# A change to a kernel

A Trainium2 kernel in raw Bass for eight cores. Each change is traced through the code before it is run; then its result is given, and at the end why.

## The inputs

From the reference program:

~~~python
kernel_name = 'mk_decoder_preln_d1_seqx_r8_e34ec3'
~~~

The reference program's inputs, by name, type and shape, before any split over the cores:

~~~text
x: float32 [16, 128, 256]
ctx_512: float32 [16, 128, 64]
L0_attn_W_qkv: float32 [256, 3072]
L0_attn_W_out: float32 [2048, 256]
L0_attn_s: float32 [1, 8, 4]
L0_xattn_Wq: float32 [2048, 256]
L0_xattn_w_kc_q: float32 [16, 128, 192]
L0_xattn_w_kc_kv: float32 [16, 128, 64]
L0_xattn_W_qr: float32 [16, 192, 64]
L0_xattn_W_kr: float32 [16, 64, 64]
L0_xattn_Wo: float32 [256, 2048]
L0_ffn_router_w: float32 [8, 256]
L0_ffn_norm_w: float32 [256]
L0_ffn_gate_w: float32 [8, 256, 128]
L0_ffn_up_w: float32 [8, 256, 128]
L0_ffn_down_w: float32 [8, 128, 256]
~~~

## The kernel

This version passes the check below. Parts that the changes do not touch are left out, as marked.

~~~python
import numpy as np
import concourse.bass as bass
from concourse import mybir
from contextlib import ExitStack
F32 = mybir.dt.float32
F32R = mybir.dt.float32r
I32 = mybir.dt.int32
ALU = mybir.AluOpType
ACT = mybir.ActivationFunctionType
AX = mybir.AxisListType
NCORES = 8
BATCHES = 16
NB = BATCHES // NCORES
P = 128
D = 256
DC = D // P
HD = 64
# ... lines 18 to 20 left out
SU, CU = 4, 2
SELF = NB * SU
UNITS = SELF + NB * CU
NSTAGE = 3
ROOT_MAGIC = 0x5f3759df
ALSO_TIMES = [HD ** -0.5, -1.0, 0.5]
RSTEPS = 8
WARM = (14, 10)
PROJ = ["k", "q0", "q1", "q2", "q3", "v"]
ROPED = ["k", "q0", "q1", "q2", "q3"]
NPROJ, NROPE = len(PROJ), len(ROPED)
# ... lines 32 to 39 stand in the diff
def self_inputs(n):
    b, u = divmod(n, SU)
    own = lambda *what: [(b, w) for w in what]
# ... lines 43 to 50 stand in the diff
BANKS = [("proj", 0, s) for s in range(3)]
MID = {2: [("b", 0)], 5: [("at", 1)], 6: [("a", 1)], 7: [("a", 3)], 8: [("n", 0)], 9: [("n", 2)]}
EARLY = {5: [("a", 0)], 6: [("at", 3)]}
LATE = {0: [("g", 0)], 1: [("g", 1)], 3: [("b", 1)], 4: [("at", 0)], 5: [("at", 2)], 6: [("a", 2)],
        7: [("cq", 0), ("cq", 1)], 8: [("n", 1)]}
for _n in range(10):
    _made, _, _turned = self_inputs(_n)
    _qk = [(_w, _b) for _b, _w in _turned] + ([("ln", 1)] if _n == 0 else [])
    _weights = [("p0", _n - 2), ("p1", _n - 2)] if _n >= 2 else []
    TURNS += _weights + _qk if _n == 3 else _qk + _weights
    TURNS += {5: [("kv", 0)], 7: [("ln", 2)], 8: [("kv", 1)]}.get(_n, [])
    _banks = [("proj", _b, PROJ.index(_w)) for _b, _w in _made]
    BANKS += _banks[:1] + MID.get(_n, []) + EARLY.get(_n, []) + _banks[1:] + LATE.get(_n, [])
TURNS += [("p0", 8), ("p1", 8), ("ln", 3), ("p0", 9), ("p1", 9), ("p0", 10), ("p1", 10), ("p0", 11), ("p1", 11),
          ("h", 0), ("h", 1), ("h", 2), ("h", 3)]
BANKS += [("n", 3), ("cq", 3), ("gate", 0), ("up", 0), ("gate", 2), ("up", 2)]
def decoder_layer(nc, x, ctx, wqkv, wout, sink, wqr_t, wkr_t, wkcq_t, wq, wkckv, wo_t, router, norm_w,
                  experts, ident, mask, rope, rope_c, tri, out):
    with ExitStack() as stack:
        def sb(name, shape, dt=F32):
            return stack.enter_context(nc.sbuf_tensor(name, shape, dt))
        def sem(name):
            return stack.enter_context(nc.semaphore(name))
# ... lines 74 to 77 left out
        stage = [sb(f"stage{i}", [P, 1024]) for i in range(NSTAGE)]
        big_w = [sb(f"big_w_{x}", [P, 6144], F32R) for x in ("hi", "lo")]
        wqkv_sb = [w[:].rearrange("p (s c n) -> p s c n", s=NPROJ, c=DC) for w in big_w]
# ... lines 81 to 85 left out
        wkr_sb = sb("wkr_sb", [P, 8, 2 * HD])
        wkckv_sb = over("wkckv_sb", [P, 16, HD], F32, "wkr_sb", 0)
        wkcq_sb = sb("wkcq_sb", [96, 2, 16, P])
        wo_sb = over("wo_sb", [P, 16, D], F32, "wkcq_sb", 0)
# ... lines 90 to 99 left out
        rope_c_sb = sb("rope_c_sb", [P, 2, HD])
        router_sb = sb("router_sb", [P, DC, 8])
        norm_sb = sb("norm_sb", [P, DC])
        router_f = sb("router_f", [P, DC, 8])
        router_w = [sb(f"router_w_{x}", [P, DC, 8], F32R) for x in ("hi", "lo")]
        tri_sb = sb("tri_sb", [P, 8, 8])
# ... lines 106 to 109 left out
        xn_whole = sb("xn_whole", [P, DC, P])
        xn_tf = [over(f"xn_tf{i}", [P, DC, P], F32, f"xn_t{i}_hi", 0) for i in range(2)]
# ... lines 112 to 119 left out
        k_t = [sb(f"k_t{i}", [P, SU, P]) for i in range(2)]
        v_n = [sb(f"v_n{i}", [P, 8, HD]) for i in range(2)]
        ctx_sb = sb("ctx_sb", [P, NB, HD])
        ctx_cos = sb("ctx_cos", [P, NB, HD])
        latents = sb("latents", [P, NB, 2, HD])
        roped = [sb(f"roped{i}", [P, 8, 4, 16]) for i in range(3)]
        fold_b = [over("fold_b0", [P, 512], F32, "xn", 0), over("fold_b1", [P, 512], F32, "roped1", 0)]
        rot = [sb(f"rot{i}", [P, 2, 8, 2, 16]) for i in range(2)]
# ... lines 128 to 134 left out
        flat_probs = [r[:].rearrange("p a b -> p (a b)")[:, 0:1024] for r in rows]
        gate_t = [flat_probs[i][:, 0:512] for i in range(2)]
        gate_s = [flat_probs[i][:, 512:1024] for i in range(2)]
        hidden = [flat_probs[2][:, i * 512:(i + 1) * 512] for i in range(2)]
        up_w = [flat_probs[3][:, i * 512:(i + 1) * 512] for i in range(2)]
# ... lines 140 to 150 left out
        ld_x, ld_const, ld_ident, ld_ctx = sem("ld_x"), sem("ld_const"), sem("ld_ident"), sem("ld_ctx")
        ld_rope = sem("ld_rope")
        ld_stage = [sem(f"ld_stage{i}") for i in range(NSTAGE)]
        ld_early = [sem(f"ld_early{i}") for i in range(NPROJ - NSTAGE)]
        ld_wkcq = [sem(f"ld_wkcq{v}") for v in range(2)]
        ld_wq = [sem(f"ld_wq{half}") for half in range(2)]
        ld_wqr, ld_wkr, ld_wo, ld_wkckv = [sem(f"ld_{x}") for x in ("wqr", "wkr", "wo", "wkckv")]
        ld_ffn = sem("ld_ffn")
        stored = sem("stored")
        w_hi, qkv_lo, qkv_lo_pool, wout_lo, expert_lo = [
# ... lines 161 to 167 stand in the diff
        zeroed = sem("zeroed")
        sink_ready = sem("sink_ready")
        scored, peaked, exped = sem("scored"), sem("peaked"), sem("exped")
        inv_ready, normed, last_normed = [sem(x) for x in ("inv_ready", "normed", "last_normed")]
        p_turned, p_t0_ready, p_t1_ready = sem("p_turned"), sem("p_t0_ready"), sem("p_t1_ready")
        pv_done, o_hi, o_ready, o_used = sem("pv_done"), sem("o_hi"), sem("o_ready"), sem("o_used")
        g_done, g_out, b_done, b_out = sem("fold_g_done"), sem("fold_g_out"), sem("fold_b_done"), sem("fold_b_out")
        at_done, at_out = sem("fold_at_done"), sem("fold_at_out")
        a_done, a_out = sem("fold_a_done"), sem("fold_a_out")
        n_done, n_hi, n_out = sem("fold_n_done"), sem("fold_n_hi"), sem("fold_n_out")
        kv_part, kv_copied, kv_turned, kv_ready = [sem(f"kv_{x}") for x in ("part", "copied", "turned", "ready")]
        cq_done, cq_ready = sem("cq_done"), sem("cq_ready")
        rw_ready, logit_done, logit_read = sem("rw_ready"), sem("logit_done"), sem("logit_read")
        r_step, r_arg_ready, r_exped, r_ready = sem("r_step"), sem("r_arg_ready"), sem("r_exped"), sem("r_ready")
        gate_done, up_done, up_read = sem("gate_done"), sem("up_done"), sem("up_read")
        gate_tanh, silu_ready, gates_weighed = sem("gate_tanh"), sem("silu_ready"), sem("gates_weighed")
        hidden_first, hidden_ready = sem("hidden_first"), sem("hidden_ready")
        h_turned, h_t_hi, h_t_ready = sem("h_turned"), sem("h_t_hi"), sem("h_t_ready")
        down_done, y_added = sem("down_done"), sem("y_added")
        def flat(t):
# ... lines 188 to 194 stand in the diff
                return [flat(w)[:, (k - SPLIT_OUT) * 1024:(k - SPLIT_OUT + 1) * 1024] for w in wout_sb]
            k = k if k < SPLIT_OUT else EXPERT_ORDER[k - SPLIT_FFN]
            return [w[:, k * 1024:(k + 1) * 1024] for w in big_w]
        def split_lo(k):
            if k < SPLIT_OUT:
                return (qkv_lo_pool, POOL_SPLITS.index(k) + 1) if k in POOL_SPLITS else \
                    (qkv_lo, VECTOR_SPLITS.index(k) + 1)
            return (wout_lo, k - SPLIT_OUT + 1) if k < SPLIT_FFN else (expert_lo, k - SPLIT_FFN + 1)
        def turn_bank(*item):
            return turn_ps[TURNS.index(item) % 2]
        def proj_bank(*item):
            return proj_ps[BANKS.index(item) % 2]
        def wait_turn_bank(pe, *item):
            i = TURNS.index(item) - 2
# ... lines 209 to 211 left out
            if kind == "ln":
                pe.wait_ge(xn_t_ready, which + 1)
            elif kind == "k":
                pe.wait_ge(k_ready, which + 1)
            elif kind[0] == "q":
                pe.wait_ge(q_ready, SU * which + int(kind[1]) + 1)
# ... lines 218 to 225 left out
        def wait_proj_bank(pe, *item):
            i = BANKS.index(item) - 2
# ... lines 228 to 232 left out
            elif kind == "proj":
                pe.wait_ge(rot_done, NROPE * BANKS[i][1] + which + 1)
            else:
                free = {"g": g_out, "b": b_out, "at": at_out, "a": a_out, "n": n_out, "cq": cq_ready,
# ... lines 237 to 248 left out
        def norm_bank(k):
            return turn_bank("ln", k)[:, 0:D] if k < 2 * NB else y_ps[:, D:2 * D]
        def queries_of(n):
            return q_t[n % 2]
        def last_of_batch(n):
            return n in (SU - 1, SELF - 1, SELF + CU - 1, UNITS - 1)
# ... lines 255 to 261 left out
            return n + 1 if halves_of(n) == 1 else UNITS - CU + 2 * (n - UNITS + CU) + half + 1
        def heads_in(n, half):
            return slice(0, 8) if halves_of(n) == 1 else slice(4 * half, 4 * half + 4)
        def batch_of(n):
            return n // SU if n < SELF else (n - SELF) // CU
        def nothing():
            pass
        block = stack.enter_context(nc.Block())
        @block.sync
        def _(sp):
# ... lines 272 to 278 stand in the diff
            def load_expert(i):
                load_chunk(SPLIT_FFN + i, experts[:, EXPERT_ORDER[i]])
            sp.dma_start(X[:], x.rearrange("b s d -> s b d")).then_inc(ld_x, 16)
            sp.dma_start(ident_sb[:], ident).then_inc(ld_ident, 16)
            load_chunk(0, wqkv[:, 0])
            sp.dma_start(rope_sb[:], rope).then_inc(ld_rope, 16)
            load_chunk(1, wqkv[:, 1])
            sp.dma_start(mask_sb[:], mask).then_inc(ld_const, 16)
            sp.dma_start(sink_sb[:], sink.partition_broadcast(P)).then_inc(ld_const, 16)
            load_chunk(2, wqkv[:, 2])
            for k in range(3, NPROJ):
                load_chunk(k, wqkv[:, k])
            sp.dma_start(wqr_sb[:], wqr_t).then_inc(ld_wqr, 16)
            sp.dma_start(wkcq_sb[:, :, 0:8], wkcq_t[:, :, 0:8]).then_inc(ld_wkcq[0], 16)
            for k in range(3):
                load_chunk(SPLIT_OUT + k, wout[:, k])
            sp.dma_start(wkcq_sb[:, :, 8:16], wkcq_t[:, :, 8:16]).then_inc(ld_wkcq[1], 16)
            sp.dma_start(ctx_sb[:], ctx.rearrange("b l d -> l b d")).then_inc(ld_ctx, 16)
            sp.dma_start(rope_c_sb[:], rope_c).then_inc(ld_ctx, 16)
            sp.dma_start(wkr_sb[:], wkr_t).then_inc(ld_wkr, 16)
            for dst, src in ((router_sb, router), (norm_sb, norm_w), (tri_sb, tri)):
                sp.dma_start(dst[:], src).then_inc(ld_ffn, 16)
            sp.wait_ge(projected, NPROJ + PROJ.index("q0") + 1)
            sp.dma_start(wq_sb[:, 0:8], wq[:, 0:8]).then_inc(ld_wq[0], 16)
            load_chunk(SPLIT_OUT + 3, wout[:, 3])
            sp.wait_ge(g_done, 2)
            sp.dma_start(wo_sb[:], wo_t).then_inc(ld_wo, 16)
            load_expert(0)
            sp.wait_ge(projected, NPROJ + PROJ.index("q2") + 1)
            sp.dma_start(wq_sb[:, 8:16], wq[:, 8:16]).then_inc(ld_wq[1], 16)
            load_expert(1)
            sp.wait_ge(b_done, 2)
            sp.dma_start(wkckv_sb[:], wkckv).then_inc(ld_wkckv, 16)
            for i in range(2, 6):
                load_expert(i)
            for b in range(NB):
                sp.wait_ge(y_added, b + 1)
                sp.dma_start(out[b], X[:, b, :]).then_inc(stored, 16)
            sp.wait_ge(stored, 16 * NB)
        @block.tensor
        def _(pe):
            def turn(dst, src):
                return nc.tensor.transpose(dst, src, ident_sb[:])
            def accumulate(ps, pairs, start, stop, left_lo, between=nothing, right_lo=None):
                for i, (left, right) in enumerate(pairs):
                    nc.tensor.matmul(ps, left[0], right[0], start=start and i == 0, stop=False)
                    if right_lo is None:
                        nc.tensor.matmul(ps, left[0], right[1], start=False, stop=False)
                if right_lo is not None:
                    pe.wait_ge(*right_lo)
# ... lines 329 to 335 left out
            def turn_norm(k):
                pe.wait_ge(xn_ready, k + 1)
                if k < 2 * NB:
                    wait_turn_bank(pe, "ln", k)
                else:
                    pe.wait_ge(x_added, k - NB + 1)
                ps = norm_bank(k)
                for c in range(DC):
                    last = turn(ps[:, c * P:(c + 1) * P], xn[k % 2][:, c * P:(c + 1) * P])
                last.then_inc(ln_turned, 1)
# ... lines 346 to 353 stand in the diff
                    for c in range(DC):
                        last = nc.tensor.matmul(proj_bank("proj", b, seq)[:], xn_whole[:, c, :], chunk[:, c, :],
# ... lines 356 to 370 stand in the diff
                ps = turn_bank(what, b)
                src = roped[ROPE_BUF[what]][:].rearrange("p a b c -> p (a b c)")
                for m in range(4):
                    last = turn(ps[:, m * P:(m + 1) * P], src[:, m * P:(m + 1) * P])
                last.then_inc(qk_turned, 1)
            def scores(n):
                b, u = batch_of(n), n % SU if n < SELF else 0
                if n < SELF:
                    pe.wait_ge(q_ready, n + 1)
                    if u == 0:
# ... lines 381 to 414 left out
            def weigh_values(n):
# ... lines 416 to 419 left out
                for j in range(2):
                    values = (v_n[n // SU][:, 2 * (n % SU) + j, :] if n < SELF else latents[:, batch_of(n), 0, :])
# ... lines 422 to 424 left out
            def project_out(n):
                w = n % SU if n < SELF else (n - SELF) % CU
                weights = wout_sb if n < SELF else fold_n
                if n < SU:
# ... lines 429 to 432 left out
                if first_of_batch(n) and n:
                    pe.wait_ge(x_added, n // SU if n < SELF else NB + (n - SELF) // CU)
# ... lines 435 to 442 left out
            def fold_queries(v):
                wait_proj_bank(pe, "g", v)
                pe.wait_ge(ld_wqr, 16)
                pe.wait_ge(ld_wkcq[v], 16)
                for m in range(4):
                    for c in range(2):
                        for j in range(2):
                            h = head(4 * v + m, j)
                            last = nc.tensor.matmul(proj_bank("g", v)[j * HD:(j + 1) * HD, m * P:(m + 1) * P],
                                                    wqr_sb[:, c, h, :], wkcq_sb[:, c, h, :],
                                                    start=(c == 0), stop=(c == 1))
                last.then_inc(g_done, 1)
            def fold_keys(v):
                wait_proj_bank(pe, "b", v)
                pe.wait_ge(g_out, v + 1)
                pe.wait_ge(ld_wkr, 16)
                for m in range(4):
                    last = nc.tensor.matmul(proj_bank("b", v)[:, m * P:(m + 1) * P], fold_g[v][:, m * P:(m + 1) * P],
                                            wkr_sb[:, 4 * v + m, :], start=True, stop=True)
                last.then_inc(b_done, 1)
            def fold_inputs(t):
                wait_proj_bank(pe, "at", t)
                pe.wait_ge(b_out, t // 2 + 1)
                pe.wait_ge(ld_wq[t // 2], 16)
                for i in range(2):
                    for j in range(2):
                        cols = slice(((2 * t + i) % 4) * P + j * HD, ((2 * t + i) % 4) * P + (j + 1) * HD)
                        last = nc.tensor.matmul(proj_bank("at", t)[j * HD:(j + 1) * HD, i * D:(i + 1) * D],
# ... lines 471 to 491 left out
            def latent_queries(i):
                b, u = divmod(i, CU)
                if u == 0:
                    pe.wait_ge(xn_t_ready, NB + b + 1)
# ... lines 496 to 500 left out
                for m in range(4):
                    for c in range(DC):
                        last = nc.tensor.matmul(latent_query_bank(i)[:, m * P:(m + 1) * P],
                                                fold_a[:, c, 4 * u + m, :], xn_tf[b][:, c, :],
# ... lines 505 to 510 left out
            fill = {"g": fold_queries, "b": fold_keys, "at": fold_inputs, "a": turn_inputs, "n": fold_outputs,
                    "cq": latent_queries}
            def logits(b):
                pe.wait_ge(xn_t_ready, 2 * NB + b + 1)
                pe.wait_ge(rw_ready, 4)
                accumulate(y_ps[:, 0:8],
                           [([t[:, c, :] for t in xn_t[b]], [w[:, c, :] for w in router_w]) for c in range(DC)],
                           True, True, (xn_t_ready, 2 * NB + b + 1)).then_inc(logit_done, 1)
            def experts_gate(b, half):
                i, cols = 2 * b + half, slice(half * 512, (half + 1) * 512)
# ... lines 521 to 527 stand in the diff
                else:
                    pe.wait_ge(silu_ready, i - 1)
                accumulate(gate_bank(i)[:],
                           [([t[:, c, :] for t in xn_t[b]], [w[:, c, cols] for w in gate_sb]) for c in range(DC)],
                           True, True, (xn_t_ready, 2 * NB + b + 1)).then_inc(gate_done, 1)
            def experts_up(b, half):
                i, cols = 2 * b + half, slice(half * 512, (half + 1) * 512)
                if i == 0:
                    pe.wait_ge(expert_lo, 6)
                if half == 0:
# ... lines 538 to 542 left out
                accumulate(up_bank(i)[:],
                           [([t[:, c, :] for t in xn_t[b]], [w[:, c, cols] for w in up_sb]) for c in range(DC)],
                           True, True, (xn_t_ready, 2 * NB + b + 1)).then_inc(up_done, 1)
# ... lines 546 to 572 left out
            project(0, "q0")
            turn_qk(0, "k")
            project(0, "q1")
            turn_qk(0, "q0")
            for n in range(10):
# ... lines 578 to 589 left out
                if n >= 2:
                    turn_weights(n - 2, MID.get(n, ()) if n < 9 else ())
# ... lines 592 to 609 left out
                for piece, i in LATE.get(n, ()):
# ... lines 611 to 654 left out
        def _(dve):
# ... lines 656 to 662 left out
            def inverse_root(dst, width):
                var, half, guess, fix = [r[:, 0:width] for r in root]
                nc.vector.tensor_scalar(half, var, -0.5, None, ALU.mult)
                yield from then(nc.vector.tensor_scalar(guess.bitcast(I32), var.bitcast(I32), -0.5,
                                                        float(ROOT_MAGIC), ALU.mult, ALU.add))
                for i in range(3):
# ... lines 669 to 673 left out
                    yield from then(nc.vector.scalar_tensor_tensor(
                        out=dst if i == 2 else guess, in0=fix, scalar=1.5, in1=guess, op0=ALU.add, op1=ALU.mult))
            def statistics(k, b):
                nc.vector.bn_stats(ln_st[:, k, :], X[:, b, :]).then_inc(stats, 1)
            def center_tokens(k, b, scale=None):
                if k >= 2:
                    dve.wait_ge(ln_turned, k - 1)
# ... lines 681 to 687 left out
            def first_norms():
# ... lines 689 to 696 left out
                yield from then(nc.vector.tensor_scalar(root[0][:], ln_mv[:, 0:NB, 1], LN_EPS, None, ALU.add))
                yield from inverse_root(ln_rs[0][:, :, 0], NB)
                also(0, slice(0, NB))
            def residual_and_norm(i):
                b, part = i % NB, 1 + i // NB
                k = NB + i
                dve.wait_ge(o_used, (SU * (i + 1)) if i < NB else SELF + CU * (i - NB + 1))
                nc.vector.tensor_tensor(X[:, b, :], y_ps[:, 0:D], X[:, b, :], ALU.add).then_inc(x_added, 1)
# ... lines 705 to 712 left out
                own, rms = root[0][:, 0:1], root[0][:, 1:2]
                yield from then(nc.vector.tensor_scalar(own, ln_mv[:, k, 1:2], LN_EPS, None, ALU.add))
                if part == 2:
                    yield from then(nc.vector.reciprocal(rms, own))
                    nc.vector.tensor_scalar(ln_square[:, b:b + 1], rms, 2.0, None, ALU.mult)
                    yield from then(nc.vector.tensor_scalar(rms, rms, ln_mv[:, k, 1:2], RMS_EPS, ALU.mult, ALU.add))
# ... lines 719 to 730 left out
            def steps_of(chain, count):
                return [lambda: next(chain, None)] * count
            def low_half(dst, whole, hi):
                return nc.vector.tensor_tensor(dst, whole, hi.bitcast(F32), ALU.subtract)
            def split(k):
                dve.wait_ge(w_hi, k + 1)
                hi, lo = split_place(k)
                low_half(lo, landing(k)[0], hi).then_inc(split_lo(k)[0], 1)
            def take_tokens(k, hi_too=False):
                hi, lo = xn_t[k % 2]
# ... lines 741 to 747 stand in the diff
                i = b * NROPE + r
                src = proj_bank("proj", b, seq)[:].rearrange("p (h t a d) -> p h t a d", t=2, a=2, d=16)[:, :, :, 0, :]
                dve.wait_ge(plain_out, i + 1)
                if i >= 2:
                    dve.wait_ge(roped_done, i - 1)
                for x in range(2):
                    last = nc.vector.scalar_tensor_tensor(
# ... lines 755 to 766 stand in the diff
                elif not scaled_here(1, b):
                    dve.wait_ge(scale_ready, b + 2)
                for half in range(2):
                    dve.wait_ge(scored, 2 * n + half + 1)
                    nc.vector.memset(gate_keeper[:, 2 * buf + half:2 * buf + half + 1], 0.0)
                    for i in range(4):
                        h = 4 * half + i
                        last = nc.vector.tensor_tensor_reduce(
                            out=rows[buf][:, h, 1:P + 1], in0=score_ps[half][:, i * P:(i + 1) * P],
                            in1=(mask_sb if masked else no_mask)[:],
                            scale=-1.0 if masked or scaled_here(1, b) else ln_also[1][:, b:b + 1],
                            scalar=rows[buf][:, h, P + 1:P + 2] if masked else -MASKED,
                            op0=ALU.add, op1=ALU.min, accum_out=neg_peak[:, buf, h:h + 1])
# ... lines 780 to 803 left out
            def take_heads(n):
                dve.wait_ge(o_hi, n + 1)
                hi, lo = head_out[n % 2]
                low_half(flat(lo), pv_ps[:], flat(hi)).then_inc(o_ready, 1)
            def fold_b_out(v):
                dve.wait_ge(b_done, v + 1)
                if v == 0:
                    dve.wait_ge(ln_turned, NB)
                else:
                    dve.wait_ge(qk_turned, NROPE + ROPED.index("q0") + 1)
# ... lines 814 to 819 left out
            def fold_n_out(t):
                dve.wait_ge(n_hi, t + 1)
                hi, lo = [flat(w)[:, t * 512:(t + 1) * 512] for w in fold_n]
                low_half(lo, proj_bank("n", t)[:], hi).then_inc(n_out, 1)
            def router_weights():
                dve.wait_ge(ld_ffn, 16 * 3)
                for c in range(DC):
                    nc.vector.tensor_scalar(router_f[:, c, :], router_sb[:, c, :], norm_sb[:, c:c + 1], None,
# ... lines 828 to 832 left out
            def router(b):
# ... lines 834 to 846 left out
                own = r_log[:, :, None].to_broadcast([P, 8, 8])
                nc.vector.tensor_tensor(r_gt[:], other, own, ALU.is_gt)
                yield from step(nc.vector.tensor_tensor(r_eq[:], other, own, ALU.is_equal))
                yield from step(nc.vector.tensor_tensor(r_eq[:], r_eq[:], tri_sb[:], ALU.mult))
                yield from step(nc.vector.tensor_tensor(r_gt[:], r_gt[:], r_eq[:], ALU.add))
# ... lines 852 to 864 left out
            def gate_silu(b, half):
# ... lines 866 to 869 left out
                nc.vector.scalar_tensor_tensor(out=gate_s[half], in0=gate_t[half], scalar=1.0,
                                               in1=gate_bank(i)[:], op0=ALU.add, op1=ALU.mult)\
# ... lines 872 to 886 left out
                nc.vector.tensor_tensor(by_expert, by_expert, r_cw[1][:, 4:8][:, :, None].to_broadcast([P, 4, P]),
                                        ALU.mult).then_inc(gates_weighed, 1)
            def take_hidden(b, half):
                dve.wait_ge(h_t_hi, 2 * b + half + 1)
                hi, lo = hidden_t[half]
                low_half(flat(lo), turn_bank("h", 2 * b + half)[:], flat(hi)).then_inc(h_t_ready, 1)
            def expert_residual(b):
                dve.wait_ge(down_done, 2 * b + 2)
                nc.vector.tensor_tensor(X[:, b, :], (pv_ps, y_ps)[b][:, 0:D], X[:, b, :], ALU.add)\
                    .then_inc(y_added, 1)
# ... lines 897 to 917 stand in the diff
                    inverse_sums(n - 1)
                if n == 3:
                    take_heads(0)
                if n == 0:
                    take_tokens(1)
                if n >= 2 and n not in (3, 7, 9):
                    take_weights(n - 2)
                for b, what in rotated:
                    rotate(b, what)
                if n == 3:
# ... lines 928 to 931 left out
                for piece, i in MID.get(n, []) + EARLY.get(n, []):
                    if piece in fold_out and n not in (7, 9):
                        fold_out[piece](i)
                for piece, i in LATE.get(n, []):
# ... lines 936 to 946 left out
            norm_2, router_0 = residual_and_norm(2), router(0)
            inverse_sums(10)
            peaks(11, [nothing] * 4 + [lambda: inverse_sums(10, 1)] + steps_of(norm_2, 3))
            weave(norm_2, nothing, lambda: inverse_sums(11), lambda: take_weights(10, both=True),
                  lambda: inverse_sums(11, 1), normalise_last, lambda: take_tokens(4, hi_too=True),
# ... lines 952 to 954 left out
            weave(residual_and_norm(3), *[nothing] * 6, lambda: gate_silu(0, 1), nothing, lambda: take_tokens(5))
            take_hidden(0, 0)
            weave(router(1))
# ... lines 958 to 965 left out
            take_hidden(1, 1)
            expert_residual(1)
        @block.scalar
        def _(act):
            def split(k):
                place, loaded = landing(k)
                act.wait_ge(*loaded)
                if k >= SPLIT_FFN:
                    act.wait_ge(projected, NB * NPROJ)
# ... lines 975 to 982 stand in the diff
                        .then_inc(xn_t_hi, 1)
            def take_plain(b, what):
                seq = PROJ.index(what)
                act.wait_ge(projected, b * NPROJ + seq + 1)
                act.wait_ge(scale_ready, 1)
                ps = proj_bank("proj", b, seq)
                scale = proj_scale(b, what)
                if what == "v":
                    nc.scalar.activation(v_n[b][:].rearrange("p a b -> p (a b)"), ps[:], ACT.Copy, scale=scale)\
                        .then_inc(v_out, 1)
                    return
                if b * NROPE + ROPE_BEFORE[what] >= 0:
                    act.wait_ge(qk_turned, b * NROPE + ROPE_BEFORE[what] + 1)
                dst = roped[ROPE_BUF[what]][:].rearrange("p h (t a) d -> p h t a d", a=2)[:, :, :, 1, :]
                src = ps[:].rearrange("p (h t a d) -> p h t a d", t=2, a=2, d=16)[:, :, :, 1, :]
                nc.scalar.activation(dst, src, ACT.Copy, scale=scale).then_inc(plain_out, 1)
            def take_qk(b, what):
                act.wait_ge(qk_turned, b * NROPE + ROPED.index(what) + 1)
                ps = turn_bank(what, b)
                if what == "k":
                    nc.scalar.activation(flat(k_t[b]), ps[:], ACT.Copy).then_inc(k_ready, 1)
                else:
                    n = b * SU + int(what[1])
                    if n >= 2:
                        act.wait_ge(scored, 2 * n - 2)
                    nc.scalar.activation(flat(q_t[n % 2]), ps[:], ACT.Copy).then_inc(q_ready, 1)
            def take_latents(b):
                act.wait_ge(kv_turned, b + 1)
                act.wait_ge(scored, 2 * SU * (b + 1))
                nc.scalar.activation(k_t[b][:, 0, :], turn_bank("kv", b)[:, 0:P], ACT.Copy).then_inc(kv_ready, 1)
            def take_latent_queries(i):
                act.wait_ge(cq_done, i + 1)
                act.wait_ge(scored, 2 * (SELF + i) - 2)
                nc.scalar.activation(flat(queries_of(SELF + i)), latent_query_bank(i)[:], ACT.Copy)\
# ... lines 1017 to 1030 left out
            def take_weights(n, both=False):
                if n:
                    act.wait_ge(pv_done, n)
                if both:
                    act.wait_ge(p_turned, 2 * n + 1)
                    nc.scalar.activation(probs_t[0][:], turn_bank("p0", n)[:], ACT.Copy).then_inc(p_t0_ready, 1)
                act.wait_ge(p_turned, 2 * n + 2)
                nc.scalar.activation(probs_t[1][:], turn_bank("p1", n)[:], ACT.Copy).then_inc(p_t1_ready, 1)
            def take_heads(n):
# ... lines 1040 to 1042 left out
                nc.scalar.activation(flat(head_out[n % 2][0]), pv_ps[:], ACT.Copy).then_inc(o_hi, 1)
            def fold_g_out(v):
                act.wait_ge(g_done, v + 1)
                nc.scalar.activation(fold_g[v][:], proj_bank("g", v)[:], ACT.Copy).then_inc(g_out, 1)
            def fold_at_out(t):
# ... lines 1048 to 1052 left out
                nc.scalar.activation(fold_at[t % 2][:], proj_bank("at", t)[:], ACT.Copy).then_inc(at_out, 1)
            def fold_a_out(t):
                act.wait_ge(a_done, t + 1)
                nc.scalar.activation(fold_a[:, :, 2 * t:2 * t + 2, :],
                                     proj_bank("a", t)[:].rearrange("p (c i k) -> p c i k", c=DC, i=2), ACT.Copy)\
                    .then_inc(a_out, 1)
            def fold_n_out(t):
                act.wait_ge(n_done, t + 1)
                act.wait_ge(o_used, SU + t // 2 + 1)
                nc.scalar.activation(flat(fold_n[0])[:, t * 512:(t + 1) * 512], proj_bank("n", t)[:], ACT.Copy)\
# ... lines 1063 to 1073 left out
            def scale_up(b, half):
# ... lines 1075 to 1081 left out
                for e in range(4):
                    cols = slice(e * P, (e + 1) * P)
                    last = nc.scalar.activation(up_w[half][:, cols], up_bank(i)[:, cols], ACT.Copy,
                                                scale=r_cw[b][:, 4 * half + e:4 * half + e + 1])
                last.then_inc(up_read, 1)
            def take_hidden(b, half):
                i = 2 * b + half
                act.wait_ge(h_turned, i + 1)
                if b:
                    act.wait_ge(down_done, i - 1)
# ... lines 1092 to 1099 stand in the diff
            split(1)
            take_plain(0, "q0")
            take_qk(0, "k")
            split(2)
# ... lines 1104 to 1116 stand in the diff
                        take_plain(b, what)
                    for piece, i in MID.get(n, ()):
                        if piece == "at":
                            fold_at_out(i)
                    if n >= 2 and n not in (3, 7, 9):
                        take_weights(n - 2)
                    if n == 9:
                        take_heads(7)
                        fold_n_out(2)
                    if n == 7:
                        take_latent_queries(1)
                    for piece, i in EARLY.get(n, ()):
                        if piece == "at":
# ... lines 1130 to 1132 left out
                if n == 0:
                    take_tokens(1)
# ... lines 1135 to 1138 left out
                if n == 7:
                    take_tokens(2)
# ... lines 1141 to 1148 left out
                for piece, i in (MID.get(n, []) if n == SELF else []) + LATE.get(n, []):
                    if piece in fold_out:
                        fold_out[piece](i)
                if n in OUT_STEP:
                    split(SPLIT_OUT + OUT_STEP[n])
                for i in EXPERT_STEP.get(n, ()):
                    split(SPLIT_FFN + i)
            take_weights(8, both=True)
            take_tokens(3)
# ... lines 1158 to 1160 left out
            split(SPLIT_FFN + 4)
            take_latent_queries(2)
            split(SPLIT_FFN + 5)
# ... lines 1164 to 1173 left out
            take_tokens(5)
# ... lines 1175 to 1184 left out
        def _(pool):
# ... lines 1186 to 1195 left out
            def add_rotated(b, what):
                i = b * NROPE + ROPED.index(what)
                pool.wait_ge(rot_done, i + 1)
                dst = roped[ROPE_BUF[what]][:].rearrange("p h (t a) d -> p h t a d", a=2)[:, :, :, 0, :]
                for t in range(2):
                    last = nc.gpsimd.tensor_tensor(dst[:, :, t, :], rot[i % 2][:, 0, :, t, :],
                                                   rot[i % 2][:, 1, :, 1 - t, :], ALU.add)
                last.then_inc(roped_done, 1)
            def split(k):
                pool.wait_ge(w_hi, k + 1)
                if k >= SPLIT_FFN and EXPERT_ORDER[k - SPLIT_FFN] < 4:
                    pool.wait_ge(at_done, 4)
                hi, lo = split_place(k)
                nc.gpsimd.tensor_tensor(lo, landing(k)[0], hi.bitcast(F32), ALU.subtract)\
                    .then_inc(split_lo(k)[0], 1)
            def place_sinks(u):
# ... lines 1212 to 1218 stand in the diff
            def gate_times_up(half):
                pool.wait_ge(silu_ready, half + 1)
                pool.wait_ge(up_read, half + 1)
                nc.gpsimd.tensor_tensor(hidden[half], gate_s[half], up_w[half], ALU.mult).then_inc(hidden_first, 1)
            def rotate_latents():
                pool.wait_ge(ld_ctx, 16 * 2)
                half = HD // 2
                nc.gpsimd.tensor_tensor(ctx_cos[:], ctx_sb[:], rope_c_sb[:, 0][:, None].to_broadcast([P, NB, HD]),
                                        ALU.mult).then_inc(kv_part, 1)
                pool.wait_ge(kv_part, 1)
                nc.gpsimd.tensor_tensor(ctx_sb[:], ctx_sb[:], rope_c_sb[:, 1][:, None].to_broadcast([P, NB, HD]),
                                        ALU.mult).then_inc(kv_part, 1)
                pool.wait_ge(kv_part, 2)
                for side in range(2):
                    nc.gpsimd.tensor_tensor(latents[:, :, side, 0:half], ctx_cos[:, :, 0:half], ctx_sb[:, :, half:HD],
                                            ALU.add)
                    last = nc.gpsimd.tensor_tensor(latents[:, :, side, half:HD], ctx_cos[:, :, half:HD],
# ... lines 1236 to 1252 stand in the diff
                    split(SPLIT_OUT + OUT_STEP[n])
                if n == 4:
                    rotate_latents()
                for i in EXPERT_STEP.get(n, ()):
                    split(SPLIT_FFN + i)
            normalise(11)
            for half in range(2):
                gate_times_up(half)
def _rope_tables():
    inv = np.power(np.float32(1.0 / 1024.0), np.linspace(0.0, 1.0, 16, dtype=np.float32)).astype(np.float32)
# ... lines 1263 to 1271 left out
def _layouts(x, ctx_512, L0_attn_W_qkv, L0_attn_W_out, L0_attn_s, L0_xattn_Wq, L0_xattn_w_kc_q,
# ... lines 1273 to 1279 left out
    wqkv = banks.reshape(DC, P, NPROJ, 512).transpose(1, 2, 0, 3).reshape(P, NPROJ, 1024)
    wout = L0_attn_W_out.reshape(4, 2, 4, HD, D).transpose(0, 2, 1, 3, 4).reshape(2048, D)
    sink = L0_attn_s.reshape(4, 2, 4).transpose(0, 2, 1).reshape(32)
    rope, rope_c = _rope_tables()
# ... lines 1284 to 1296 left out
    tri = np.broadcast_to((pos[None, :8] < pos[:8, None]).astype(np.float32), (P, 8, 8))
    return dict(
        x=x, ctx=ctx_512, wqkv=wqkv, wout=rows(wout).reshape(P, 4, 1024), sink=sink, wqr_t=wqr,
        wkr_t=wkr, wkcq_t=wkcq, wq=rows(L0_xattn_Wq),
        wkckv=L0_xattn_w_kc_kv.transpose(1, 0, 2), wo_t=rows(L0_xattn_Wo.T),
        router=rows(L0_ffn_router_w.T), norm_w=rows(L0_ffn_norm_w), experts=experts,
        ident=np.eye(P, dtype=np.float32), mask=mask, rope=rope, rope_c=rope_c, tri=tri)
def kernel(**inputs):
# ... lines 1305 to 1309 left out
    split = {"x", "ctx"}
    arrays, args = [{} for _ in range(NCORES)], {}
    for name, a in laid_out.items():
        shares = a.reshape(NCORES, NB, *a.shape[1:]) if name in split else [a] * NCORES
# ... lines 1314 to 1321 left out
~~~

## The check

Each version is built for the chip and then run in the instruction-level simulator with its race detector on. The run must end, and the outputs must be finite and agree with the reference within bounds. A version can fail by a data race, a semaphore race, a deadlock, NaN or inf, wrong values, a read of memory that it has not written, or a refusal by the build. The simulator fills memory that was never written with NaN and refuses most reads of bytes that still belong to an earlier tile. The race detector takes semaphore waits and drains, with what follows from them, as order. Queue order serves between TensorE's matmuls and transposes, except in the row-tile case below; on another engine it does not order a compute instruction's write after an earlier compute instruction's read, whatever the distance. It also counts as data races, when nothing orders them, two engines on one PSUM bank and 32-partition quadrant, reads included; two matmuls from different row tiles of one tiling mode into one bank and quadrant; and two Pool instructions in which different Q7 cores both read or both write the same 16 partitions, the cores being counted from each operand's start partition. A wait on an engine's compute instruction covers its earlier compute instructions. Most reads of SBUF or PSUM bytes last written under another tensor's name are refused, padding included.

## Change 1, to the kernel above

~~~diff
--- before.py
+++ after.py
@@ -32,8 +32,7 @@
 ROPE_BUF = {"k": 0, "q0": 1, "q1": 2, "q2": 0, "q3": 2}
 ROPE_BEFORE = {"k": 3 - NROPE, "q0": 1 - NROPE, "q1": 4 - NROPE, "q2": 0, "q3": 2}
 SPLIT_OUT, SPLIT_FFN, NSPLIT = 6, 10, 16
-POOL_SPLITS, VECTOR_SPLITS = [1, 5], [0, 2, 3, 4]
-WHOLE = 3
+POOL_SPLITS, VECTOR_SPLITS = [0, 1, 2], [3, 4, 5]
 EXPERT_ORDER = [4, 5, 0, 1, 2, 3]
 OUT_STEP = {0: 0, 1: 1, 3: 2, 4: 3}
 EXPERT_STEP = {5: [0], 6: [1], 7: [2], 8: [3], 10: [4, 5]}
@@ -43,8 +42,8 @@
     next_ = lambda *what: [(b + 1, w) for w in what if b + 1 < NB]
     if n >= SELF:
         return [], [], []
-    return [(own("q2"), own("q2"), own("q1")),
-            (own("q3", "v"), own("q3"), own("q2")),
+    return [(own("q2", "q3"), own("q2"), own("q1")),
+            (own("v"), own("q3"), own("q2")),
             (next_("k", "q0"), next_("k", "q0"), own("q3")),
             (next_("q1"), next_("q1"), next_("k", "q0"))][u]
 TURNS = [("ln", 0), ("k", 0), ("q0", 0)]
@@ -161,7 +160,6 @@
             sem(f"w_{x}") for x in ("hi", "qkv_lo", "qkv_lo_pool", "wout_lo", "expert_lo")]
         x_added, stats, norm_step, scale_ready = [sem(x) for x in ("x_added", "stats", "norm_step", "scale_ready")]
         xn_ready, ln_turned, xn_t_hi, xn_t_ready = sem("xn_ready"), sem("ln_turned"), sem("xn_t_hi"), sem("xn_t_ready")
-        xn_whole_ready = sem("xn_whole_ready")
         projected, v_out = sem("projected"), sem("v_out")
         plain_out, rot_done, roped_done, qk_turned = sem("plain_out"), sem("rot_done"), sem("roped_done"), sem("qk_turned")
         k_ready, q_ready = sem("k_ready"), sem("q_ready")
@@ -188,7 +186,7 @@
             return t[:].rearrange("p a b -> p (a b)")
         def landing(k):
             if NSTAGE <= k < NPROJ:
-                return flat_probs[NPROJ - k], (ld_early[k - NSTAGE], 16)
+                return flat_probs[k - NSTAGE + 1], (ld_early[k - NSTAGE], 16)
             return stage[k % NSTAGE][:], (ld_stage[k % NSTAGE], 16 * (1 if k < NSTAGE else k // NSTAGE))
         def split_place(k):
             if SPLIT_OUT <= k < SPLIT_FFN:
@@ -272,7 +270,7 @@
             def load_chunk(k, src):
                 if k >= NPROJ:
                     sp.wait_ge(*split_lo(k - NSTAGE if k >= NPROJ + NSTAGE else k - NPROJ))
-                    if k - NPROJ < WHOLE:
+                    if k - NPROJ < NSTAGE:
                         sp.wait_ge(projected, k - NPROJ + 1)
                 place, (loaded, _) = landing(k)
                 sp.dma_start(place, src).then_inc(loaded, 16)
@@ -346,8 +344,8 @@
             def project(b, what):
                 seq = PROJ.index(what)
                 wait_proj_bank(pe, "proj", b, seq)
-                if b == 0 and seq < WHOLE:
-                    pe.wait_ge(xn_whole_ready, 1)
+                if b == 0:
+                    pe.wait_ge(xn_t_ready, 1)
                     place, loaded = landing(seq)
                     pe.wait_ge(*loaded)
                     chunk = place.rearrange("p (c n) -> p c n", c=DC)
@@ -356,15 +354,12 @@
                                                 start=c == 0, stop=c == DC - 1)
                     last.then_inc(projected, 1)
                     return
-                if seq in (0, WHOLE):
-                    pe.wait_ge(xn_t_hi, b + 1)
-                first_use = (b == 0) == (seq >= WHOLE)
-                if first_use:
-                    pe.wait_ge(w_hi, seq + 1)
+                if seq == 0:
+                    pe.wait_ge(xn_t_hi, b)
+                pe.wait_ge(w_hi, seq + 1)
                 accumulate(proj_bank("proj", b, seq)[:],
                            [([t[:, c, :] for t in xn_t[b]], [w[:, seq, c, :] for w in wqkv_sb]) for c in range(DC)],
-                           True, True, (xn_t_ready, b + 1),
-                           right_lo=split_lo(seq) if first_use else None).then_inc(projected, 1)
+                           True, True, (xn_t_ready, b + 1), right_lo=split_lo(seq)).then_inc(projected, 1)
             def turn_qk(b, what):
                 pe.wait_ge(roped_done, b * NROPE + ROPED.index(what) + 1)
                 wait_turn_bank(pe, what, b)
@@ -521,7 +516,7 @@
                 if i == 0:
                     pe.wait_ge(expert_lo, 4)
                 if half == 0:
-                    pe.wait_ge(xn_t_hi, NB + b + 1)
+                    pe.wait_ge(xn_t_hi, NB + b)
                     wait_proj_bank(pe, "gate", i)
                 elif b == 0:
                     pe.wait_ge(peaked, 2 * UNITS)
@@ -741,7 +736,7 @@
                 if hi_too:
                     dve.wait_ge(ln_turned, k + 1)
                     nc.vector.tensor_copy(flat(hi), norm_bank(k)).then_inc(xn_t_hi, 1)
-                dve.wait_ge(xn_t_hi, k + 1 if k < NB else k + 1 - NB)
+                dve.wait_ge(xn_t_hi, k if k < NB else k - NB)
                 low_half(flat(lo), norm_bank(k), flat(hi)).then_inc(xn_t_ready, 1)
             def rotate(b, what):
                 r, seq = ROPED.index(what), PROJ.index(what)
@@ -755,12 +750,21 @@
                         out=rot[i % 2][:, x], in0=src, scalar=proj_scale(b, what),
                         in1=rope_sb[:, x][:, None].to_broadcast([P, 8, 2, 16]), op0=ALU.mult, op1=ALU.mult)
                 last.then_inc(rot_done, 1)
+            def add_rotated(b, what):
+                i = b * NROPE + ROPED.index(what)
+                dve.wait_ge(rot_done, i + 1)
+                dst = roped[ROPE_BUF[what]][:].rearrange("p h (t a) d -> p h t a d", a=2)[:, :, :, 0, :]
+                for t in range(2):
+                    last = nc.vector.tensor_tensor(dst[:, :, t, :], rot[i % 2][:, 0, :, t, :],
+                                                   rot[i % 2][:, 1, :, 1 - t, :], ALU.add)
+                last.then_inc(roped_done, 1)
             def peaks(n, others=(), middle=()):
                 buf, u, masked = n % 4, n % SU, n < SELF
                 if n >= 4:
                     dve.wait_ge(p_turned, 2 * (n - 3))
                 elif n:
-                    dve.wait_ge(*split_lo(NPROJ - n))
+                    dve.wait_ge(*split_lo(NSTAGE + n - 1))
+                    dve.wait_ge(projected, NSTAGE + n)
                 b = batch_of(n)
                 if masked:
                     dve.wait_ge(sink_ready, buf + 1)
@@ -897,21 +901,17 @@
             dve.wait_ge(zeroed, 1)
             dve.wait_ge(ld_x, 16)
             weave(first_norms())
-            take_tokens(0)
-            split(0)
             dve.wait_ge(ld_rope, 16)
-            rotate(0, "k")
-            rotate(0, "q0")
-            split(2)
-            rotate(0, "q1")
+            for what in ("k", "q0", "q1"):
+                rotate(0, what)
+                add_rotated(0, what)
             dve.wait_ge(ld_const, 16 * 2)
             fold_out = {"b": fold_b_out, "a": fold_a_out, "n": fold_n_out}
             for n in range(10):
                 _, rotated, _ = self_inputs(n)
                 peaks(n, middle=[lambda: take_heads(6)] if n == 9 else ())
-                if n == 0:
-                    split(3)
-                    split(4)
+                if n < 3:
+                    split(3 + n)
                 if n >= 4 and n not in (7, 9):
                     take_heads(n - 3)
                 if n and n != 7:
@@ -975,8 +975,8 @@
                 nc.scalar.activation(split_place(k)[0], place, ACT.Copy).then_inc(w_hi, 1)
             def take_tokens(k):
                 act.wait_ge(ln_turned, k + 1)
-                if NB <= k < 2 * NB:
-                    nc.scalar.activation(flat(xn_tf[k % 2]), norm_bank(k), ACT.Copy)\
+                if k == 0 or NB <= k < 2 * NB:
+                    nc.scalar.activation(flat(xn_tf[k % 2] if k else xn_whole), norm_bank(k), ACT.Copy)\
                         .then_inc(xn_t_ready, 1)
                 else:
                     nc.scalar.activation(flat(xn_t[k % 2][0]), norm_bank(k), ACT.Copy)\
@@ -1092,8 +1092,6 @@
                 nc.scalar.activation(flat(hidden_t[half][0]), turn_bank("h", i)[:], ACT.Copy).then_inc(h_t_hi, 1)
             act.wait_ge(zeroed, 1)
             nc.scalar.activation(table_keeper[:], no_mask[:, 0:1], ACT.Exp)
-            act.wait_ge(ln_turned, 1)
-            nc.scalar.activation(flat(xn_whole), norm_bank(0), ACT.Copy).then_inc(xn_whole_ready, 1)
             take_tokens(0)
             split(0)
             take_plain(0, "k")
@@ -1104,13 +1102,12 @@
             take_plain(0, "q1")
             take_qk(0, "q0")
             split(3)
-            split(4)
             fold_out = {"g": fold_g_out, "at": fold_at_out, "n": fold_n_out}
             for n in range(10):
                 made, _, turned = self_inputs(n)
                 def between():
-                    if n == 0:
-                        split(5)
+                    if n in (0, 1):
+                        split(4 + n)
                     for b, what in turned if n == 3 else ():
                         take_qk(b, what)
                     for b, what in made[:1]:
@@ -1212,7 +1209,8 @@
                 if u == 0:
                     pool.wait_ge(ld_const, 16 * 2)
                 else:
-                    pool.wait_ge(*split_lo(NPROJ - u))
+                    pool.wait_ge(*split_lo(NSTAGE + u - 1))
+                    pool.wait_ge(projected, NSTAGE + u)
                 nc.gpsimd.tensor_scalar(rows[u][:, :, P + 1].rearrange("p (j m) -> p m j", j=2),
                                         sink_sb[:, 8 * u:8 * u + 8].rearrange("p (m j) -> p m j", j=2), -1.0, None,
                                         ALU.mult).then_inc(sink_ready, 1)
@@ -1236,17 +1234,17 @@
                                                    ctx_sb[:, :, 0:half], ALU.add)
                 last.then_inc(kv_copied, 1)
             nc.gpsimd.memset(no_mask[:], 0.0).then_inc(zeroed, 1)
-            add_rotated(0, "k")
-            add_rotated(0, "q0")
-            split(1)
-            add_rotated(0, "q1")
             place_sinks(0)
-            split(5)
-            for u in range(1, SU):
-                place_sinks(u)
+            pool.wait_ge(roped_done, 3)
+            for k in POOL_SPLITS[:2]:
+                split(k)
             for n in range(12):
                 if n:
                     normalise(n - 1)
+                if n < 3:
+                    place_sinks(n + 1)
+                if n == 1:
+                    split(POOL_SPLITS[2])
                 for b, what in self_inputs(n)[1]:
                     add_rotated(b, what)
                 if n in OUT_STEP:
~~~

### Trace

1. Hunks in order.
 - `POOL_SPLITS`/`VECTOR_SPLITS` become [0,1,2]/[3,4,5]; `WHOLE` goes.
 - `q3` moves from n=1 to n=0 in the made list, so `BANKS` changes.
 - `xn_whole_ready` goes.
 - `landing(3..5)` becomes `flat_probs[1..3]`, ascending.
 - `load_chunk` uses `NSTAGE`, the same value 3.
 - `project` for b=0 is whole fp32 for all six; b=1 always waits for hi and lo.
 - The `xn_t_hi` thresholds drop by one in `project`, `experts_gate` and `take_tokens`.
 - DVE gets `add_rotated` for k, q0, q1 and loses `take_tokens(0)` and its early splits.
 - `peaks` and `place_sinks` wait on other splits and on `projected`.
 - ACT writes `xn_whole` in `take_tokens(0)`; its split(4) and split(5) move to n=0 and n=1.
 - Pool places sinks inside its loop and splits 0, 1, then 2 at n=1.

2. Token counts. ACT k=0 gives `xn_t_ready`=1. k=1: ACT hi gives `xn_t_hi`=1, DVE waits 1 and gives ready=2. k=2,3 on ACT give ready 3 and 4. k=4: DVE makes hi (2), waits k-NB=2, gives ready=5. k=5: hi=3, wait 3, ready=6. The gate waits for NB+b = 2, 3; logits wait for 5, 6. Batch 1 projection waits `xn_t_hi` >= 1 = b. Could ready=1 be met by DVE? Its first increment follows `xn_t_hi` 1, which ACT issues after k=0, and a wait covers earlier ACT work. All counts match.

3. `roped_done` has two producers. DVE makes 1 to 3, then Pool 4 onward. Pool runs `pool.wait_ge(roped_done, 3)` before its first add, so no early threshold can be met by Pool. In DVE, rotate i=2 overwrites `rot[0]` and waits `roped_done` >= 1; add i reads after `rot_done` >= i+1. The add's operands all start at partition 0 in SBUF, `[P,8,16]` each, legal for VectorE. The destination takes the a=0 half while ACT writes a=1.

4. Landing buffers. Chunk 3 is in rows[1], 4 in rows[2], 5 in rows[3]. Each has three readers: ACT hi, DVE lo, PE.
 - `place_sinks(1)`: lo of 3 (`qkv_lo` 1), `projected` 4 = q2.
 - `place_sinks(2)`: lo of 4, `projected` 5 = q3.
 - `place_sinks(3)`: lo of 5, `projected` 6 = v.
 `peaks(n)` waits the same pair. The lo split itself waited for hi, so ACT's read should be covered; that rests on `w_hi`, taken next. The stages: chunks 6, 7, 8 wait lo of 0, 1, 2 and `projected` 1, 2, 3. PE's whole reads are covered.

5. `w_hi` is a count and `split(k)` waits k+1, so for that wait alone to serve, ACT must split in order. ACT: 0, 1, 2, 3, then 4 inside n=0. The end of n=0 runs `split(SPLIT_OUT + OUT_STEP[n])`, chunk 6, while chunk 5 comes only inside n=1. So chunk 6 makes `w_hi`=6 and chunk 5 makes it 7. Does DVE's split(5), waiting `w_hi` >= 6, read chunk 5's hi before it is written? The wait alone does not prevent it.

6. Another order must be found. DVE split(5) follows `peaks(2)`, which waits `sink_ready` >= 3. That comes from `place_sinks(2)` in Pool's n=1. Pool's n=0 ends with its own split(6), waiting `w_hi` >= 7, and 7 arrives only when both chunks 6 and 5 are done on ACT. Hence: ACT split(5), `w_hi` 7, Pool, `sink_ready` 3, DVE split(5). Ordered, though indirectly. Pool's split(6) sees its hi as well. PE's use of chunk 5 for batch 1 comes at n=5, far behind that chain. After chunk 5 the order is 7, 8, 9 again, with counts 8, 9, 10.

7. Does Pool's wait for `w_hi` 7 in n=0 deadlock? ACT must get into n=1. Its chunk 6 needs the SP load, which needs lo of 0, done by Pool before the loop. `peaks(1)` needs `sink_ready` 2, made by Pool in n=0 ahead of split(6), and lo of 3. Turning q2 needs `roped_done` 4, also ahead of it. Chunk 5 needs `ld_early[2]`, loaded without a wait. No printed need of ACT before split(5) lies beyond Pool's wait.

8. Pool start. `place_sinks(0)` needs constants. `roped_done` 3 needs `plain_out` 3, hence ACT's take of k and split(2), which need only loads and PE's turn of k; that turn needs DVE's `roped_done` 1. Closed without Pool.
 n=0: `place_sinks(1)` needs DVE split(3) after `peaks(0)` and q2 projected.
 n=1: normalise(0) needs DVE's inverse sums in n=1, then `place_sinks(2)` needs split(4), issued in DVE n=1 before those sums. Then split(2) releases SP's chunk 8, and only then `wkcq[1]`, which g1 in n=1 uses. Pool reaches split(2) without g1.
 n=2: normalise(1) needs sums made after `peaks(2)` and split(5), then `place_sinks(3)` frees `peaks(3)`. No cycle.

9. Banks. `BANKS` is now k0, q0, q1, q2, q3, g0, v, g1, with k1 at 8 as before. q3 (4) waits q1's `rot_done` 3. g0 (5) waits q2's `rot_done` 4. v (6) waits q3's `rot_done` 5, made in DVE n=1 after `peaks(1)` and the sums of 0. g1 waits `g_out` 1. ACT's q3 needs `qk_turned` 3, the turn of q1 in n=0. Bank and reader match, since rotation follows `plain_out`.
 The new point is g0: DVE rotates q2 after `take_tokens(1)`, which needs PE's norm turn 1. If PE ran g0 before that turn, it would hang. PE's place for that turn is in left-out lines; `TURNS` puts it in n=0 next to q1, and ACT does `take_tokens(1)` before its LATE pieces. No fault is shown.

10. `xn_whole` is its own tensor, written by ACT before `xn_t_ready` 1. q0's turn into the bank of ln 0 waits `xn_t_ready` 1, after ACT's read. `xn_t[0]` is no longer written for batch 0, and its next readers come after k=4 writes hi and lo. Batch 0 values are now all full fp32 products, so accuracy does not drop.

11. Weighing. The riskiest access is DVE's read of chunk 5's hi under a count that chunk 6 can meet; Pool's `w_hi` 7 wait before `place_sinks(2)`, joined to `dve.wait_ge(sink_ready, buf + 1)`, closes it. The remaining doubt is PE's unseen order around g0. The forecast is that the version passes.

Verdict before the run: it passes the check (chance of passing: 77 in 100).

### Result

The version deadlocked.

~~~text
DeadlockException: Deadlock detected!
simulate(): machine quiescent with 12 timeline(s) still parked — deadlock:
  Core 0: PE waits for DVE, DVE waits for PE.
  Core 0: PE is stuck at I-489 (EventSemaphore, just before kernel.py:322): rot_done (Sem137) is 9 and must be >= 10. DVE I-1382 (TensorScalarPtr, kernel.py:749) would add 1, but comes 3 instructions after I-1378, where DVE is stuck.
  Core 0: DVE is stuck at I-1378 (TensorCopy, kernel.py:806): p_turned (Sem150) is 6 and must be >= 7. PE I-503 (Matmult, kernel.py:319) would add 1, but comes 11 instructions after I-489, where PE is stuck; 17 more instructions would add to it.
  Core 0: ACT is stuck at I-1912 (EventSemaphore, just before kernel.py:991): projected (Sem134) is 11 and must be >= 12. PE I-497 (Matmult, kernel.py:332) would add 1, but comes 6 instructions after I-489, where PE is stuck.
  Core 0: SP is stuck a
~~~

## Trying a fix

The message, cut at "SP is stuck a", has PE short of `rot_done` 10 (9 counted), DVE short of `p_turned` 7 (6 counted). `rot_done` 10 is batch 1's q3. The moved `own("q2", "q3")` also serves batch 1, so `BANKS` runs q2, q3, at0, v: v at n=5 reuses q3's bank and waits for its rotation. DVE rotates that q3 only at n=5, after `take_weights(3)`, which likely is the stuck TensorCopy. PE's `turn_weights(3)` likely follows project v. ACT's wait for `projected` 12 is that v. Batch 0 has no weights to take at n=1. A repair can keep PE's n=5 projection independent of DVE's later rotation. Limiting the move to batch 0 restores q2, at0, q3, at1, a0, v; reordering DVE would touch unseen dependencies.

~~~diff
--- before.py
+++ after.py
@@ -43,6 +43,6 @@
     if n >= SELF:
         return [], [], []
-    return [(own("q2", "q3"), own("q2"), own("q1")),
-            (own("v"), own("q3"), own("q2")),
+    return [(own("q2") if b else own("q2", "q3"), own("q2"), own("q1")),
+            (own("q3", "v") if b else own("v"), own("q3"), own("q2")),
             (next_("k", "q0"), next_("k", "q0"), own("q3")),
             (next_("q1"), next_("q1"), next_("k", "q0"))][u]
~~~

At n=5 PE's first projection is q3 again, waiting only for q2's `rot_done` 9, which the message shows reached. v then reuses at1's bank. Both batches still project in the order k to v, so `projected` counts stand, and from n=2 on `BANKS` has the passing kernel's order and parity. Batch 0 keeps the early q3. The remaining risk is a later race hidden by this deadlock, such as the indirect ordering around `w_hi`; that weighs moderately. Chance of passing: 84 in 100.

The patched version passed the check.

The run confirms that the cycle at n=5 is gone and that no further fault showed; it was not run on a chip. The patch cures the fault and gives up batch 1's early q3. The forecast's "waiting only for q2's `rot_done` 9" holds for the bank: `pe.wait_ge(w_hi, seq + 1)` follows. The place of `take_weights(3)` before the rotation in DVE's n=5 is printed. That the stuck TensorCopy belongs to it, and that `turn_weights(3)` follows project v on PE, rested on left-out lines. Rotating q3 before `take_weights(3)` in DVE's n=5 is another place, untested.

## Why change 1 failed

The rule comes from the code: two in-order queues may not each wait for an increment that stands behind the other's wait. Before the change `at` 0 and q3 of batch 1 followed q2 in `BANKS`, so q3 waited for a rotation that DVE had made at n=4, and v waited for `at` 1. The waits are real semaphore waits, so a chip would hang too (not run).

The trace in hindsight. Step 9 went wrong. It traced only batch 0: "v (6) waits q3's `rot_done` 5, made in DVE n=1". That holds because weights are first taken at `n >= 2`, so no `take_weights` stands before that rotation. The step stopped at k1 and spent its doubt on g0, without tracing the waits of batch 1. Step 11 kept that doubt as the only one left and forecast a pass. Step 1 had recorded the move as "from n=1 to n=0", leaving out that `self_inputs` uses `divmod(n, SU)` and moves n=5 to n=4 as well.

Extending `BANKS` to 16 shows which rotation v of batch 1 needs. The printed DVE order, `take_weights(n - 2)` and then `rotate`, with v ahead in `BANKS` of the `MID` piece that `turn_weights` is given, points to the cycle; PE's own lines there are left out, and the message bears the order out. Steps 7 and 8 found no cycle, but covered only the opening iterations. Their counts and those of step 2 were not what failed, and the patched version passed with them.

To carry over. When a generated bank order shared by several batches changes, extend the list through every batch and check each two-back wait against what the releasing engine does first in that iteration, above all where a step such as `take_weights` is absent from the matching iteration of the first batch.
